# A change to a kernel

A Trainium2 kernel in raw Bass. Each change is traced through the code before it is run; then its result is given, and at the end why.

## The inputs

The reference program's inputs, by name, type and shape:

~~~text
x: float32 [4, 1024, 256]
ctx_1024: float32 [4, 77, 256]
mask_BxS2_bk0: bool [4, 77]
L0_attn_wq: float32 [1024, 256]
L0_attn_wk: float32 [1024, 256]
L0_attn_wv: float32 [1024, 256]
L0_attn_wo: float32 [256, 1024]
L0_xattn_Wq: float32 [256, 256]
L0_xattn_bq: float32 [256]
L0_xattn_Wkv: float32 [256, 512]
L0_xattn_bkv: float32 [512]
L0_xattn_Wo: float32 [256, 256]
L0_xattn_bo: float32 [256]
L0_ffn_w_red: float32 [256, 16]
L0_ffn_wg: float32 [8, 16]
L0_ffn_W1: float32 [8, 256, 512]
L0_ffn_b1: float32 [8, 512]
L0_ffn_W2: float32 [8, 512, 256]
L0_ffn_b2: float32 [8, 256]
L1_attn_W_qkv: float32 [256, 192]
L1_attn_b_qkv: float32 [192]
L1_attn_W_out: float32 [64, 256]
L1_attn_b_out: float32 [256]
L1_xattn_in_proj_weight: float32 [256, 768]
L1_xattn_in_proj_bias: float32 [768]
L1_xattn_out_proj_weight: float32 [256, 256]
L1_xattn_out_proj_bias: float32 [256]
L1_ffn_w_r: float32 [256, 1]
L1_ffn_b_r: float32 [1]
L1_ffn_W1: float32 [256, 1024]
L1_ffn_b1: float32 [1024]
L1_ffn_W2: float32 [1024, 256]
L1_ffn_b2: float32 [256]
~~~

## The kernel

This version passes the check below. Parts that the changes do not touch are left out, as marked.

~~~python
from contextlib import ExitStack
import concourse.bass as bass
from concourse import mybir
F32 = mybir.dt.float32
F32R = mybir.dt.float32r
BF16 = mybir.dt.bfloat16
I32 = mybir.dt.int32
ALU = mybir.AluOpType
ACT = mybir.ActivationFunctionType
AX = mybir.AxisListType
P = 128
D = 256
# ... lines 13 to 15 left out
        self.sems = sems
        self.count = {}
# ... lines 18 to 20 left out
    def inc(self, name, n=1):
        self.count[name] = self.count.get(name, 0) + n
    def at(self, name, back=0):
        value = self.count.get(name, 0) - back
        if self.reg is not None and self.per.get(name, 0):
            assert value > 0 or self.mute, name
            return self.reg * self.per[name] + value
        return value
# ... lines 29 to 34 left out
        self.count = dict(start)
# ... lines 36 to 39 left out
        self.count = {k: start.get(k, 0) + trips * n for k, n in per.items()}
class Writer(Tally):
    def __init__(self, nc, eng, role, sems, weights=0):
        super().__init__(sems)
        self.nc, self.eng, self.role = nc, eng, role
        self.weights = weights
    def on(self, role):
        return self.role == role and not self.mute
    def wait(self, name, value):
        if isinstance(value, int) and value <= 0:
            return
        self.eng.wait_ge(self.sems[name], value)
    def waits(self, *pairs):
        pairs = [(name, value if isinstance(value, int) else self.eng.to_reg(value)) for name, value in pairs]
        if not all(isinstance(value, int) for _, value in pairs):
            self.eng.wait_ge(self.sems["w"], self.weights)
        for name, value in pairs:
            self.wait(name, value)
    def fixed(self, value):
        return value if isinstance(value, int) else self.eng.snap(value)
# ... lines 60 to 65 left out
class Room:
    def __init__(self, nc, ctx, tag):
        self.nc, self.ctx, self.tag = nc, ctx, tag
        self.sems = []
# ... lines 70 to 73 left out
    def sb(self, name, shape, dt=F32):
        return self.ctx.enter_context(self.nc.sbuf_tensor(f"{self.tag}_{name}", shape, dt))
    def ps(self, name, shape, dt=F32):
        return self.ctx.enter_context(self.nc.psum_tensor(f"{self.tag}_{name}", shape, dt))
    def sem(self, name):
        self.sems.append(self.nc.alloc_semaphore(name=f"{self.tag}_{name}"))
        return self.sems[-1]
class Choice(Room):
    def __init__(self, nc, ctx, X, B, w_r, b_r, W1, b1, W2, b2):
        super().__init__(nc, ctx, "h")
        NT = X.shape[1]
# ... lines 85 to 87 left out
        self.w_r, self.b_r, self.W1, self.b1, self.W2, self.b2 = w_r, b_r, W1, b1, W2, b2
# ... lines 89 to 100 left out
        self.rows = self.sb("rows", [P, 2, S])
# ... lines 102 to 106 left out
        self.before = self.sb("before", [P, TB + 1])
# ... lines 108 to 112 left out
        self.at = self.sb("at", [P, NT], I32)
        self.xc = self.sb("xc", [P, 2, self.KEEP // P, D])
        self.bk = self.sb("bk", [P, NT], I32)
        self.weights = nc.dram_tensor("weights_scratch", (B, S), F32, kind="Internal").ap()
        self.apart = [nc.dram_tensor(f"chosen_in{b}", (S, D), F32, kind="Internal").ap() for b in range(B)]
        names = ["cst", "wr", "w", "pr", "wd", "col", "cnt", "selb", "sel", "pd", "at", "bk"]
        names += [f"{n}{b}" for n in ("out", "rows", "sc", "x") for b in range(B)]
        self.s = {n: self.sem(n) for n in names}
# ... lines 121 to 126 left out
        eng.affine_select(out=self.trib[:, :], in_=self.trib[:, :], compare_op=ALU.is_ge, fill=0.0, base=-1,
                          pattern=[[1, P]], channel_multiplier=-1).then_inc(self.s["cst"], 1)
        eng.tensor_copy(self.li[:, :], self.place[:, :]).then_inc(self.s["cst"], 1)
# ... lines 130 to 136 left out
    def weigh(self, w, b, k):
# ... lines 138 to 140 left out
        if w.on("vector"):
# ... lines 142 to 144 left out
            w.eng.tensor_tensor(self.prod[:, :, :], self.X[:, t:t + 2, :], self.wrow[:, :].unsqueeze(1).to_broadcast([P, 2, D]),
                                ALU.mult).then_inc(self.s["pr"], 1)
            w.eng.wait_ge(self.s["pr"], n + 1)
# ... lines 148 to 158 left out
    def read(self, w, b):
        if w.on("sync"):
# ... lines 161 to 163 left out
            w.eng.dma_start(self.rows[:, b % 2, :], self.weights[b, :].partition_broadcast(P)).then_inc(self.s[f"rows{b}"], 16)
    def count(self, w, b, t):
        n = b * self.TB + t
        if w.on("vector"):
            w.eng.wait_ge(self.s["col"], b + 1)
            w.eng.wait_ge(self.s[f"rows{b}"], 16)
# ... lines 170 to 184 left out
    def rank(self, w, b, ps):
        TB = self.TB
        w.eng.wait_ge(self.s["selb"], b + 1)
        w.eng.matmul(ps[:, 0:TB + 1], self.trib[:, :], self.selb[:, b, :], start=True, stop=False)
        for t in range(TB):
            last = w.eng.matmul(ps[:, t + 1:TB + 1], self.onesb[:, :], self.selb[:, b, t:t + 1].to_broadcast([P, TB - t]),
                                start=False, stop=t == TB - 1)
        return last
    def places(self, w, b):
        TB, k = self.TB, 5 * b
        cols = slice(b * TB, (b + 1) * TB)
        if w.on("vector"):
            w.eng.scalar_tensor_tensor(out=self.u[:, :], in0=self.li[:, :], scalar=self.before[:, TB:TB + 1],
                                       in1=self.before[:, 0:TB], op0=ALU.add, op1=ALU.subtract).then_inc(self.s["pd"], 1)
            w.eng.wait_ge(self.s["pd"], k + 1)
            w.eng.tensor_tensor(self.d0[:, :], self.before[:, 0:TB], self.u[:, :], ALU.subtract).then_inc(self.s["pd"], 1)
# ... lines 201 to 205 left out
            w.eng.tensor_copy(self.at[:, cols], self.dest[:, :]).then_inc(self.s["at"], 1)
# ... lines 207 to 211 left out
    def scatter(self, w, b, t):
        if w.on("gpsimd"):
            n = b * self.TB + t
            w.eng.wait_ge(self.s["at"], b + 1)
            w.eng.indirect_dma_start(self.apart[b], bass.IndirectOffsetOnAxis(ap=self.at[:, n:n + 1], axis=0), self.X[:, n, :], None)\
# ... lines 217 to 222 left out
def make_identity(pool, tile, sem):
    pool.memset(tile[:, :], 0.0).then_inc(sem, 1)
    pool.wait_ge(sem, 1)
    pool.affine_select(out=tile[:, :], in_=tile[:, :], compare_op=ALU.not_equal, fill=1.0, base=0,
                       pattern=[[-1, P]], channel_multiplier=1).then_inc(sem, 1)
def layer0_self_attention(nc, x, wqT, wkT, wvT, woT, y):
    TOK = x.shape[0]
    HD = 64
    SEG = wqT.shape[1] // HD
    ROWS = SEG * HD
    GH = 4
    GT = GH * HD
    NG = TOK // GT
    KC = ROWS // P
# ... lines 237 to 247 stand in the diff
        xs = m.sb("xs", [P, 2, D])
# ... lines 249 to 255 stand in the diff
        kA = m.sb("kA", [P, 2, ROWS], F32R)
        kB = m.sb("kB", [P, 2, ROWS], F32R)
        vd = m.sb("vd", [P, 2, KC, HD])
        pr = m.sb("pr", [P, RING, ROWS])
        total = m.sb("total", [P, 2, ROWS])
        nmax = m.sb("nmax", [P, 2, KC])
        nT = m.sb("nT", [KC, 2, P])
        rowmask = m.sb("rowmask", [KC, KC, P], mybir.dt.bfloat16)
        oU = m.sb("oU", [P, 512])
        turned = m.sb("turned", [P, 512])
        rec = m.sb("rec", [P, 512])
        inv = m.sb("inv", [P, 512 // 32])
        oT = m.sb("oT", [P, 2, KC, P])
        res = m.sb("res", [P, 2, D])
        bst = m.sb("bst", [P, 2, 6])
        mv = m.sb("mv", [P, 2, 2])
        rstd = m.sb("rstd", [P, 2, 4])
        zero = m.sb("zero", [P, 1])
        mhalf = m.sb("mhalf", [P, 1])
        eps = m.sb("eps", [P, 1])
        idle = m.sb("idle", [1, 1])
        psS = m.ps("psS", [P, 2, 2, 512])
        psX = m.ps("psX", [P, 2, 512])
        psO = m.ps("psO", [P, 512])
# ... lines 280 to 286 stand in the diff
            slots[0, "3d"] = slots[2, "3b"] = ("O",)
            slots[2, "3"] = ("T",)
            for n, place in enumerate(((0, "k6"), (1, "k1"), (2, "k6"), (2, "k7"))):
# ... lines 290 to 297 stand in the diff
                row, slot = w.fixed(g % NG * GT), w.fixed(g % XB)
                w.waits(("var", w.at("var")), ("mi", w.at("mi")))
                w.eng.dma_start(xg[:, bass.ds(slot, 1), :, :],
                                x[bass.ds(row, GT), :].rearrange("(t p) c -> p t c", p=P)).then_inc(sems["x"], 16)
# ... lines 302 to 313 stand in the diff
                w.wait("md", w.at("md", back[0]))
                w.wait("ma", w.at("ma", back[1]))
                if kind == "T":
                    w.wait("x", w.at("x"))
                    for cc in range(2):
                        for tt in range(2):
# ... lines 320 to 335 stand in the diff
                            last = w.eng.matmul(ps[:, :], xp[:, cc, tt * P:(tt + 1) * P], wp[:, cc, c2 * 512:(c2 + 1) * 512],
                                                start=n == 0 and cc == 0, stop=n == 2 and cc == 1)
                elif kind == "S":
                    w.wait("ad", w.at("ad", 3 if more else 0))
                    for q in range(2):
                        last = w.eng.matmul(ps[q * HD:(q + 1) * HD, :], ones[:, :], total[:, buf, q * 512:(q + 1) * 512],
                                            start=True, stop=True)
                elif kind == "O":
                    w.wait("w", 16)
                    w.wait("ot", w.at("ot"))
                    for c in range(KC):
                        last = w.eng.matmul(ps[:, 0:D], oT[:, buf, c, :], wo[:, c, :], start=c == 0, stop=c == KC - 1)
                last.then_inc(sems["mi"], 1)
            w.inc("mi")
            if kind == "T":
                if w.on("scalar"):
                    w.wait("mi", w.at("mi"))
                    w.wait("xl", w.at("xl"))
                    w.eng.activation(xT[:, :, :].rearrange("p a b -> p (a b)"), ps[:, :], ACT.Copy).then_inc(sems["ma"], 1)
                    w.eng.activation(xh[:, :, :].rearrange("p a b -> p (a b)"), ps[:, :], ACT.Copy).then_inc(sems["ma"], 1)
                if w.on("vector"):
                    w.wait("ma", w.at("ma", -2))
                    w.eng.tensor_tensor(xl[:, :, :].rearrange("p a b -> p (a b)"), xT[:, :, :].rearrange("p a b -> p (a b)"),
                                        xh[:, :, :].rearrange("p a b -> p (a b)").bitcast(F32), ALU.subtract).then_inc(sems["xl"], 1)
# ... lines 360 to 382 stand in the diff
                    w.wait("bv", w.at("bv"))
                    w.wait("mi", w.at("mi"))
                    w.eng.activation(vg[:, tt, c2 * 512:(c2 + 1) * 512], ps[:, :], ACT.Copy).then_inc(sems["ma"], 1)
            elif kind == "S":
                if w.on("vector"):
                    w.wait("mi", w.at("mi"))
                    w.eng.transpose(turned[:, :], ps[:, :]).then_inc(sems["md"], 1)
            elif kind == "O":
                if w.on("vector"):
                    w.wait("mi", w.at("mi"))
                    w.wait("yo", w.at("yo"))
                    xr = xg[:, bass.ds(G % XB, 1), buf, :].rearrange("p a c -> p (a c)")
                    w.eng.tensor_tensor(res[:, buf, :], ps[:, 0:D], xr, ALU.add).then_inc(sems["md"], 1)
            w.inc("ma" if kind in "TV" else "md")
        def moments(w, buf):
            if w.on("vector"):
                w.wait("md", w.at("md"))
                w.link(w.eng.bn_stats(bst[:, buf, :], res[:, buf, :]), "dv")
                w.eng.memset(idle[:, :], 0.0)
                w.eng.bn_aggr(mv[:, buf, :], bst[:, buf, :]).then_inc(sems["var"], 1)
# ... lines 403 to 405 left out
        def root(w, buf):
            if w.on("gpsimd"):
                w.wait("y", w.at("y"))
                w.wait("var", w.at("var"))
                w.link(w.eng.tensor_tensor(rstd[:, buf, 0:1], mv[:, buf, 1:2], eps[:, :], ALU.add), "pl")
                w.link(w.eng.tensor_tensor(rstd[:, buf, 1:2], rstd[:, buf, 0:1], mhalf[:, :], ALU.pow), "pl")
                w.link(w.eng.tensor_tensor(rstd[:, buf, 2:3], mv[:, buf, 0:1], rstd[:, buf, 1:2], ALU.mult), "pl")
                w.eng.tensor_tensor(rstd[:, buf, 3:4], zero[:, :], rstd[:, buf, 2:3], ALU.subtract).then_inc(sems["rstd"], 1)
            else:
                w.inc("pl", 3)
            w.inc("rstd")
        def norm_out(w, G, buf):
            if w.on("scalar"):
                w.wait("rstd", w.at("rstd"))
                w.eng.activation(res[:, buf, :], res[:, buf, :], ACT.Identity, bias=rstd[:, buf, 3:4],
                                 scale=rstd[:, buf, 1:2]).then_inc(sems["y"], 1)
            w.inc("y")
            if w.on("sync"):
                row = w.fixed(G * GT + buf * P)
# ... lines 425 to 441 stand in the diff
                tt, half = j // 2, j % 2
                for c2 in range(2):
                    w.eng.dma_start(vd[c2 * HD:(c2 + 1) * HD, b, :, :],
                                    vg[half * HD:(half + 1) * HD, tt, c2 * 512:(c2 + 1) * 512]
                                    .rearrange("p (k d) -> p k d", d=HD)).then_inc(sems["bv"], 16)
            w.inc("bv", 2 * 16)
        def largest(w, i, b, back=None):
            u, half = i // 2, i % 2
            if w.on("tensor"):
                if i == 0:
                    w.wait(f"a{b}", w.at(f"a{b}"))
                    w.wait("mn", w.at("mn"))
                if back is not None:
                    w.wait("md", w.at("md", back))
                w.wait("mxr", w.at("mxr", 1))
                w.eng.matmul(psX[:, half, :], qA[:, b, u * P:(u + 1) * P], kA[:, b, half * 512:(half + 1) * 512],
                             start=True, stop=True).then_inc(sems["mx"], 1)
            w.inc("mx")
            if w.on("vector"):
                w.wait("mx", w.at("mx"))
                w.eng.tensor_reduce(nmax[:, half, u:u + 1], psX[:, half, :], AX.X, ALU.max, negate=True)\
                    .then_inc(sems["mxr"], 1)
            w.inc("mxr")
        def max_rows(w, b):
            if w.on("tensor"):
                w.wait("mxr", w.at("mxr"))
                for half in range(2):
                    last = w.eng.transpose(psX[0:KC, 0, half * P:(half + 1) * P], nmax[:, half, :], ident[:, :])
                last.then_inc(sems["mt"], 1)
            w.inc("mt")
            if w.on("vector"):
                w.wait("mt", w.at("mt"))
                w.link(w.eng.tensor_copy(nT[:, 0, :], psX[0:KC, 0, 0:P]), "dv")
                w.eng.tensor_tensor(nT[:, 1, :], nT[:, 0, :], psX[0:KC, 0, P:2 * P], ALU.min).then_inc(sems["mn"], 1)
            else:
                w.inc("dv")
            w.inc("mn")
        def masked(w, b):
            if w.on("vector"):
                w.wait("mn", w.at("mn"))
                w.eng.tensor_tensor(qB[0:KC, b, :].rearrange("p (u q) -> p u q", q=P),
                                    nT[:, 1, :].unsqueeze(1).to_broadcast([KC, KC, P]), rowmask[:, :, :], ALU.mult)\
                    .then_inc(sems["mb"], 1)
            w.inc("mb")
        def scores(w, kc, b, a):
            half = kc % 2
            if w.on("tensor"):
# ... lines 489 to 492 left out
                elif kc == 0:
                    w.wait("mb", w.at("mb"))
                kt, qt = (kB, qB) if a else (kA, qA)
                for q in range(2):
                    last = w.eng.matmul(psS[:, half, q, :], kt[:, b, kc * P:(kc + 1) * P], qt[:, b, q * 512:(q + 1) * 512],
# ... lines 498 to 503 left out
            n = w.count.get("e", 0) % RING
            if w.on("scalar"):
                w.wait("s", w.at("s"))
                w.wait("pv", w.at("pv", {0: 3, 1: 2}.get(kc, 1 - kc % 2)))
# ... lines 508 to 511 left out
        def add_up(w, kc, buf):
# ... lines 513 to 515 left out
            if w.on("gpsimd"):
# ... lines 517 to 522 left out
                w.eng.tensor_tensor(total[:, buf, :], first, pr[:, n, :], ALU.add).then_inc(sems["ad"], 1)
            w.inc("ad")
        def values(w, kc, b):
            n = w.count.get("pv", 0) % RING
            if w.on("tensor"):
                if kc == 0:
                    w.wait("bv", w.at("bv"))
                    w.wait("nm", w.at("nm"))
                w.wait("e", w.at("pv", -1))
                for q in range(2):
                    last = w.eng.matmul(psO[q * HD:(q + 1) * HD, :], vd[:, b, kc, :], pr[:, n, q * 512:(q + 1) * 512],
# ... lines 534 to 536 left out
        def take_out(w):
            if w.on("scalar"):
                w.wait("pv", w.at("pv"))
                w.wait("ot", w.at("ot"))
                w.eng.activation(oU[:, :], psO[:, :], ACT.Copy).then_inc(sems["nm"], 1)
            w.inc("nm")
        def turn_back(w):
            if w.on("vector"):
                w.wait("md", w.at("md"))
# ... lines 546 to 559 left out
        def group(w, G, first=False, left=2):
            last = left == 0
            for j in range(GH):
                more = not (last and j == GH - 1)
                b, nb = j % 2, (j + 1) % 2
                old = not (first and j == 0)
                def step(i):
                    if not more:
                        return
                    before = (j - 1) % GH
                    back = None
                    if (i == 0 and (before, "3c") in SLOTS) or (i == 1 and (before, "3c") not in SLOTS):
                        back = int((before, "3d") in SLOTS and not (first and j == 1))
                    if i == 13 and (j, "2b") in SLOTS:
                        back = 0
                    largest(w, i, nb, back)
                def piece(where, bank=None, under=(0, 0)):
                    task = SLOTS.get((j, where))
                    ahead = 2 if task == ("T",) or j == 3 else 1
                    if task is None or (not old if task[0] == "O" else ahead > left):
                        return under
                    if task[0] == "O":
                        misc(w, task, G - (j == 0), 1 if j == 0 else 0, bank=bank, back=under)
                    else:
                        misc(w, task, G + ahead, (G + ahead) % 2, bank=bank, back=under)
                    return under[0] + int(task[0] in "QKO"), under[1] + {"T": 2, "V": 1}.get(task[0], 0)
                for p in range(KC // 2):
                    for kc in (2 * p, 2 * p + 1):
                        scores(w, kc, b, 0)
                        step(2 * kc)
                        scores(w, kc, b, 1)
                        add_up(w, kc, j % 2)
                        outs = j % 2 == 1 and not (first and j == 1)
                        if outs and kc == 2:
                            root(w, 1 if j == 1 else 0)
# ... lines 595 to 601 stand in the diff
                        piece(f"k{kc}")
                        if old and kc == 4:
                            turn_back(w)
                        if old and kc == 5:
                            divide(w, (j - 1) % GH)
                    if p == 1:
                        piece("1")
                    if p in (1, 2):
                        values(w, 2 * p - 2, b)
                        values(w, 2 * p - 1, b)
                        if p == 1 and old:
                            misc(w, ("S",), G, (j + 1) % 2)
                        if p == 1 and more:
                            build_v(w, (j + 1) % GH, nb)
                    if p == 2:
                        under = piece("2")
                        if w.on("tensor") and (j, "2b") in SLOTS:
                            w.wait("mxr", w.at("mxr"))
                        piece("2b", bank=psX[:, 1, :], under=under)
# ... lines 621 to 623 left out
                if more:
                    max_rows(w, nb)
                rest_first = left > 0 and SLOTS.get((j, "3"), ("T",))[0] in "QK"
                if more and not rest_first:
                    masked(w, nb)
                first_d, first_a = under = piece("3")
                if more and rest_first:
                    masked(w, nb)
                under = piece("3b", bank=psX[:, 1, :], under=under)
                if w.on("tensor") and (j, "3c") in SLOTS:
                    w.wait("mn", w.at("mn"))
                under = piece("3c", bank=psX[:, 0, :], under=under)
                piece("3d", under=(under[0] - first_d, under[1] - first_a))
                if j == 1 and not last:
                    load_x(w, G + 2)
        def walk(w):
            banks = [psS[:, i // 2, i % 2, :] for i in range(4)] + [psX[:, i, :] for i in range(2)] + [psM[:, :]]
# ... lines 641 to 656 stand in the diff
                for c2 in range(2):
                    misc(w, ("V", tt, c2), 0, 0, bank=banks[2 * tt + c2], back=(0, 2 * tt + c2))
            build_v(w, 0, 0)
            if w.role == "tensor":
                w.wait("md", w.at("md"))
            ahead = [t for t, place in zip(QK, PLACES, strict=True) if place[0] == 3]
            for i in range(2 * KC):
                largest(w, i, 0)
                if i == 3:
# ... lines 666 to 673 stand in the diff
                w.wait("md", w.at("md"))
            group(w, 0, first=True)
            w.loop(w.eng, NG - 3, lambda i: group(w, i + 1))
            group(w, NG - 2, left=1)
            group(w, NG - 1, left=0)
            misc(w, ("S",), NG - 1, 1, more=False)
            turn_back(w)
            divide(w, GH - 1)
            misc(w, ("O",), NG - 1, 1)
            moments(w, 1)
            root(w, 1)
            norm_out(w, NG - 1, 1)
            return w
        @block.sync
        def _(eng):
            w = walk(Writer(nc, eng, "sync", sems, weights=16))
# ... lines 690 to 692 left out
            make_identity(eng, ident, sems["cst"])
            eng.memset(mhalf[:, :], -0.5).then_inc(sems["cst"], 1)
            eng.memset(eps[:, :], EPS).then_inc(sems["cst"], 1)
            eng.memset(zero[:, :], 0.0).then_inc(sems["cst"], 1)
            eng.memset(rowmask[:, :, :], 0.0).then_inc(sems["cst"], 1)
            eng.wait_ge(sems["cst"], 6)
            eng.affine_select(out=rowmask[:, :, :], in_=rowmask[:, :, :], compare_op=ALU.not_equal, fill=1.0, base=0,
                              pattern=[[-1, KC], [0, P]], channel_multiplier=1).then_inc(sems["cst"], 1)
            eng.wait_ge(sems["cst"], 7)
            walk(Writer(nc, eng, "gpsimd", sems))
        @block.vector
        def _(eng):
            eng.memset(ones[:, :], 1.0).then_inc(sems["cstv"], 1)
            eng.memset(qB[0:HD, :, :].bitcast(F32), 0.0).then_inc(sems["cstv"], 1)
            eng.memset(kB[0:HD, :, :].bitcast(F32), 0.0).then_inc(sems["cstv"], 1)
            eng.wait_ge(sems["cstv"], 3)
            eng.memset(kB[0:KC, :, :].bitcast(F32), 1.0).then_inc(sems["cstv"], 1)
            eng.wait_ge(sems["cst"], 7)
# ... lines 711 to 718 stand in the diff
            walk(Writer(nc, eng, "scalar", sems))
        @block.tensor
        def _(eng):
            eng.wait_ge(sems["cst"], 2)
            eng.wait_ge(sems["cstv"], 4)
            walk(Writer(nc, eng, "tensor", sems))
def cross_attention(nc, tag, X, y, kv, w_q, b_q, w_k, b_k, w_v, b_v, w_o, b_o, mask, hall=None):
    B, TK, _ = kv.shape
    NT = X.shape[1]
    H, HD, R, NQ = 16, 16, 32, 4
    BT = 512
# ... lines 730 to 733 left out
    RB = 3
    NS = 16 * (4 if mask is not None else 3)
    K4 = NQ * TK
    with ExitStack() as ctx:
        m = Room(nc, ctx, tag)
        wq, wk = (m.sb(n, [P, 2, NQ * P]) for n in ("wq", "wk"))
        wv, wo = (m.sb(n, [P, 2, D]) for n in ("wv", "wo"))
        bq, bk = (m.sb(n, [P, NQ]) for n in ("bq", "bk"))
        bqs, bks = (m.sb(n, [P, NQ]) for n in ("bqs", "bks"))
        bv = m.sb("bv", [P, D])
# ... lines 744 to 750 left out
        mb = m.sb("mb", [TK, B])
# ... lines 752 to 754 left out
        xT = m.sb("xT", [P, 2, BT])
# ... lines 756 to 759 left out
        E = m.sb("E", [TK, 2, NQ, BT])
# ... lines 761 to 773 left out
        psS = m.ps("psS", [P, NQ, 512])
        psO = m.ps("psO", [P, 512])
        psM = m.ps("psM", [P, RB, 512])
        names = ("cst", "cstv", "x", "cx", "wk", "wq", "wv", "wo", "mi", "m0", "m1", "m2", "k", "kf", "kb", "qr", "qm", "s",
                 "ex", "pv", "tk", "dv", "ot", "xb", "var", "pl", "rstd", "y")
        sems = {n: m.sem(n) for n in names}
        block = ctx.enter_context(nc.Block())
        came = {}
        def bank(w):
            return w.count.get("mi", 0) % RB
        def turn_context(w, cc):
# ... lines 785 to 790 left out
                last.then_inc(sems["mi"], 1)
            w.inc("mi")
            if w.on("scalar"):
                w.wait("mi", w.at("mi"))
                w.eng.activation(cxT[:, cc, :], psM[:, k, 0:B * TK], ACT.Copy).then_inc(sems[f"m{k}"], 1)
            w.inc(f"m{k}")
            came["cx", cc] = (f"m{k}", w.at(f"m{k}"))
        def turn_mask(w):
# ... lines 799 to 803 left out
                last.then_inc(sems["mi"], 1)
            w.inc("mi")
            if w.on("vector"):
                w.wait("mi", w.at("mi"))
                w.eng.tensor_copy(mb[:, :], psM[0:TK, k, 0:B * P:P]).then_inc(sems[f"m{k}"], 1)
            w.inc(f"m{k}")
            came["mask"] = (f"m{k}", w.at(f"m{k}"))
        def keys(w):
            if w.on("tensor"):
                w.wait("wk", NS)
# ... lines 814 to 821 left out
            if w.on("scalar"):
                w.eng.wait_ge(sems["cstv"], 8)
# ... lines 824 to 828 left out
            if w.on("vector"):
                for c in range(NQ):
                    w.wait("kf", c + 1)
                    for i in range(4):
                        rows = slice(R * i, R * i + R)
# ... lines 834 to 841 left out
        def context_values(w, half):
            k = bank(w)
            if w.on("tensor"):
                w.wait("wv", 32)
# ... lines 846 to 851 left out
                last.then_inc(sems["mi"], 1)
            w.inc("mi")
            if w.on("vector"):
                w.wait("wv", 32)
# ... lines 856 to 871 left out
                last.then_inc(sems["mi"], 1)
# ... lines 873 to 879 left out
        def queries(w, n, c):
            k = bank(w)
            if w.on("tensor"):
                w.wait("wq", 16)
# ... lines 884 to 888 left out
                last.then_inc(sems["mi"], 1)
# ... lines 890 to 908 left out
                             kblk[:, c, b, :, :].rearrange("p i k -> p (i k)"), start=True, stop=True).then_inc(sems["mi"], 1)
# ... lines 910 to 916 left out
        def turn_max(w, n):
# ... lines 918 to 923 left out
                last.then_inc(sems["mi"], 1)
            w.inc("mi")
            if w.on("scalar"):
                w.wait("mi", w.at("mi"))
                w.wait("qm", w.at("qm"))
                w.eng.activation(nT[:, :], psM[0:H, k, :], ACT.Copy).then_inc(sems[f"m{k}"], 1)
# ... lines 930 to 935 left out
        def scores(w, n, c):
            b = n // BB
            seq = w.count.get("s", 0)
            if w.on("tensor"):
# ... lines 940 to 942 left out
                for i in range(4):
                    rows = slice(R * i, R * i + R)
# ... lines 945 to 948 left out
            if w.on("scalar"):
                w.wait("s", w.at("s"))
                w.wait("pv", seq - 1)
                out, src = (t.rearrange("p a b -> p (a b)") for t in (E[:, seq % 2, :, :], psS[0:TK, :, :]))
                if mask is not None:
                    if seq == 0:
                        w.wait(*came["mask"])
                    w.eng.activation(out, src, ACT.Exp, bias=mb[:, b:b + 1]).then_inc(sems["ex"], 1)
                else:
                    w.eng.activation(out, src, ACT.Exp).then_inc(sems["ex"], 1)
# ... lines 959 to 996 left out
        def outputs(w, n, half):
# ... lines 998 to 1008 left out
                last.then_inc(sems["mi"], 1)
# ... lines 1010 to 1026 left out
            if w.on("gpsimd"):
# ... lines 1028 to 1030 left out
                w.link(w.eng.tensor_tensor(rstd[:, half, 0, :], mv[:, half, :, 1], eps[:, :], ALU.add), "pl")
                w.link(w.eng.tensor_tensor(rstd[:, half, 1, :], rstd[:, half, 0, :], mhalf[:, :], ALU.pow), "pl")
                w.link(w.eng.tensor_tensor(rstd[:, half, 2, :], mv[:, half, :, 0], rstd[:, half, 1, :], ALU.mult), "pl")
                w.eng.tensor_tensor(rstd[:, half, 3, :], zero[:, :], rstd[:, half, 2, :], ALU.subtract).then_inc(sems["rstd"], 1)
# ... lines 1035 to 1044 left out
        def rank(w, b):
            k = bank(w)
            if w.on("tensor"):
                w.wait(f"m{k}", w.at(f"m{k}"))
                hall.rank(w, b, psM[:, k, :]).then_inc(sems["mi"], 1)
            w.inc("mi")
            if w.on("vector"):
                w.wait("mi", w.at("mi"))
                w.eng.tensor_copy(hall.before[:, :], psM[:, k, 0:hall.TB + 1]).then_inc(sems[f"m{k}"], 1)
# ... lines 1054 to 1181 left out
        def _(eng):
            eng.dma_start(cx[:, :, :], kv.rearrange("b k c -> k b c")).then_inc(sems["cx"], 16)
            eng.dma_start(wk[:, :, :], w_k.rearrange("(a p) o -> p a o", p=P)).then_inc(sems["wk"], 16)
            if y is not None:
                eng.dma_start(X[:, 0:4, :], y.rearrange("(t p) c -> p t c", p=P)[:, 0:4, :]).then_inc(sems["x"], 16)
            eng.dma_start(wv[:, :, :], w_v.rearrange("(a p) o -> p a o", p=P)).then_inc(sems["wv"], 16)
            eng.dma_start(bv[:, :], b_v.partition_broadcast(P)).then_inc(sems["wv"], 16)
# ... lines 1189 to 1197 left out
            make_identity(eng, ident, sems["cst"])
            eng.memset(mhalf[:, :], -0.5).then_inc(sems["cst"], 1)
            eng.memset(eps[:, :], EPS).then_inc(sems["cst"], 1)
            eng.memset(zero[:, :], 0.0).then_inc(sems["cst"], 1)
            eng.memset(kblk[:, :, :, :, :].rearrange("p c b i k -> p (c b i k)").bitcast(F32), 0.0).then_inc(sems["cst"], 1)
            eng.wait_ge(sems["cst"], 6)
            walk(Writer(nc, eng, "gpsimd", sems))
        @block.vector
        def _(eng):
            eng.memset(vP[:, :, :, :], 0.0).then_inc(sems["cstv"], 1)
            eng.wait_ge(sems["cstv"], 1)
            eng.memset(vP[:, :, :, HD:HD + 1], 1.0).then_inc(sems["cstv"], 1)
            eng.wait_ge(sems["cst"], 2)
            eng.tensor_reduce(sel0[:, :], ident[:, 0::R], AX.X, ALU.add).then_inc(sems["cstv"], 1)
            eng.tensor_reduce(sel17[:, :], ident[:, HD + 1::R], AX.X, ALU.add).then_inc(sems["cstv"], 1)
            eng.wait_ge(sems["wk"], NS)
            if mask is not None:
                eng.tensor_scalar(mbias[:, :, :], mraw[:, :].bitcast(mybir.dt.uint8).rearrange("p (b k) -> p b k", k=TK), FAR, None,
                                  ALU.mult).then_inc(sems["cstv"], 1)
            else:
                eng.memset(mbias[:, :, :], 0.0).then_inc(sems["cstv"], 1)
            eng.tensor_scalar(bqs[:, :], bq[:, :], SCALE, None, ALU.mult).then_inc(sems["cstv"], 1)
            eng.wait_ge(sems["cstv"], 6)
            eng.tensor_tensor(bqs[:, :], bqs[:, :], sel17[:, :].to_broadcast([P, NQ]), ALU.add).then_inc(sems["cstv"], 1)
            eng.tensor_tensor(bks[:, :], bk[:, :], sel0[:, :].to_broadcast([P, NQ]), ALU.add).then_inc(sems["cstv"], 1)
            eng.wait_ge(sems["cstv"], 8)
            eng.wait_ge(sems["cst"], 6)
            walk(Writer(nc, eng, "vector", sems))
        @block.scalar
        def _(eng):
            for t, src in ((bk, b_k), (bq, b_q)):
                eng.dma_start(t[:, :], src).then_inc(sems["wk"], 16)
            if mask is not None:
                eng.dma_start(mraw[:, :], mask.partition_broadcast(P)).then_inc(sems["wk"], 16)
            eng.dma_start(wq[:, :, :], w_q.rearrange("(a p) o -> p a o", p=P)).then_inc(sems["wq"], 16)
# ... lines 1233 to 1238 left out
            eng.wait_ge(sems["cst"], 2)
            walk(Writer(nc, eng, "tensor", sems))
GELU = ACT.Gelu
def sort_by_expert(nc, X, xT, w_red, wg, score, pos, rows, xs):
    NT = X.shape[1]
    E, G = wg.shape
    NJ = rows.shape[1]
    FILLS = 4
    PAIRS = NT // 2
    with ExitStack() as ctx:
# ... lines 1249 to 1260 left out
        mx = m.sb("mx", [P, NT])
# ... lines 1262 to 1274 left out
        at = m.sb("at", [P, NT, E])
# ... lines 1276 to 1287 left out
        sems = {n: m.sem(n) for n in names}
# ... lines 1289 to 1299 left out
        def turn(w, k):
# ... lines 1301 to 1308 left out
            dst = xT[:, :, k * 2 * P:(k + 1) * 2 * P]
            src = psT[:, k % 4, :].rearrange("p (c t) -> p c t", c=2)
# ... lines 1311 to 1344 left out
        def _(eng):
# ... lines 1346 to 1349 left out
            dst = xs.rearrange("(j p) c -> p j c", p=P)
# ... lines 1351 to 1355 left out
            make_identity(eng, ident, sems["cst"])
            eng.memset(half[:, :], 0.5).then_inc(sems["cst"], 1)
            for e in range(E):
                eng.memset(first[:, e:e + 1], float(E - e)).then_inc(sems["cst"], 1)
            eng.wait_ge(sems["cst"], C_HALF + E)
            eng.wait_ge(sems["nv"], 2)
            eng.tensor_tensor(nrm[:, 1:2], nrm[:, 0:1], half[:, :], ALU.pow).then_inc(sems["np"], 1)
            eng.memset(ones[:, :], 1.0).then_inc(sems["cst"], 1)
            eng.memset(tri[:, :], 1.0).then_inc(sems["cst"], 1)
            eng.iota(ints[:, 0:NJ], [[1, NJ]], base=0, channel_multiplier=0).then_inc(sems["cst"], 1)
            eng.iota(ints[:, NJ:NJ + NT], [[P, NT]], base=0, channel_multiplier=0).then_inc(sems["cst"], 1)
            eng.iota(ints[:, NJ + NT:], [[0, 1]], base=0, channel_multiplier=1).then_inc(sems["cst"], 1)
            eng.wait_ge(sems["cst"], C_SCAN - 1)
            eng.affine_select(out=tri[:, :], in_=tri[:, :], compare_op=ALU.is_ge, fill=0.0, base=-1,
                              pattern=[[1, P]], channel_multiplier=-1).then_inc(sems["cst"], 1)
# ... lines 1371 to 1391 left out
            eng.wait_ge(sems["cst"], C_IDENT)
# ... lines 1393 to 1472 left out
def chosen_mlp(nc, X, hall, back, out):
    B, TB, S, KEEP = hall.B, hall.TB, hall.S, hall.KEEP
# ... lines 1475 to 1477 left out
    GR = 4
    with ExitStack() as ctx:
        m = Room(nc, ctx, "f")
        ident = m.sb("ident", [P, P])
        xT = m.sb("xT", [P, 2, B * KEEP])
# ... lines 1483 to 1501 left out
        sems = {n: m.sem(n) for n in names}
# ... lines 1503 to 1601 left out
                w.link(w.eng.tensor_tensor(rs[:, q, 0, :], mv[:, q, :, 1], eps[:, :].to_broadcast([P, GR]), ALU.add), "pl")
# ... lines 1603 to 1610 left out
        def normed(w, b, k):
            q = (2 * b + k) % 2
            row = (b * TB + k * GR) * P
# ... lines 1614 to 1650 left out
            make_identity(eng, ident, sems["cst"])
            for t in range(2, TB):
                hall.scatter(w, 1, t)
            eng.memset(mhalf[:, :], -0.5).then_inc(sems["cst"], 1)
            eng.memset(eps[:, :], EPS).then_inc(sems["cst"], 1)
            eng.wait_ge(sems["cst"], 4)
# ... lines 1657 to 1741 left out
def layer1_self_attention(nc, X, xT, w_qkv, b_qkv, w_out, b_out, B):
    NT = X.shape[1]
    TB = NT // B
    S = TB * P
    HD = w_out.shape[0]
    KC = S // P
    SCALE = HD ** -0.5
    NW = 16 * 7
    with ExitStack() as ctx:
        m = Room(nc, ctx, "s")
        wq = m.sb("wq", [P, 2, HD])
# ... lines 1753 to 1762 left out
        pr = m.sb("pr", [P, 2, S])
# ... lines 1764 to 1780 left out
        psS = m.ps("psS", [P, 2, 2, 512])
# ... lines 1782 to 1785 left out
        sems = {n: m.sem(n) for n in names}
        block = ctx.enter_context(nc.Block())
        came = {}
        def bank(w):
# ... lines 1790 to 1798 left out
                last.then_inc(sems["mi"], 1)
# ... lines 1800 to 1807 left out
                                         bias=bq[r, :]).then_inc(sems["ch"], 1)
# ... lines 1809 to 1827 left out
                last.then_inc(sems["mi"], 1)
# ... lines 1829 to 1832 left out
                w.eng.activation(kA[0:HD, d, cols], psX[0:HD, k, :], ACT.Identity, bias=bkv[0:HD, :]).then_inc(sems["ch"], 1)
# ... lines 1834 to 1853 left out
                last.then_inc(sems["mi"], 1)
# ... lines 1855 to 1869 left out
                             start=True, stop=True).then_inc(sems["mi"], 1)
# ... lines 1871 to 1892 left out
                w.eng.transpose(psX[0:16, k, 0:P], m16[:, :].bitcast(F32), ident[:, :]).then_inc(sems["mi"], 1)
# ... lines 1894 to 1962 left out
                last.then_inc(sems["mi"], 1)
# ... lines 1964 to 1983 left out
                w.link(w.eng.tensor_tensor(rstd[:, h, 0, :], mv[:, h, :, 1], eps[:, :], ALU.add), "pl")
# ... lines 1985 to 2082 left out
        def _(eng):
            src = w_qkv.rearrange("(a p) o -> p a o", p=P)
# ... lines 2085 to 2128 left out
def expert_mlps(nc, xs, rows, W, os):
    NJ = rows.shape[1]
    SLOTS = 8
    LW = W.shape[1]
# ... lines 2133 to 2135 left out
    with ExitStack() as ctx:
        m = Room(nc, ctx, "e")
        ident = m.sb("ident", [P, P])
        wt = m.sb("wt", [P, SLOTS, LW])
        at = m.sb("at", [P, SLOTS, 1], I32)
        xg = m.sb("xg", [P, SLOTS, D])
        xT = m.sb("xT", [P, 2, 2, P])
# ... lines 2143 to 2154 left out
        def load(w, j, slot):
            if w.on("sync"):
                row = w.fixed(j * P)
# ... lines 2158 to 2173 left out
        def turn(w, slot):
            par = slot % 2
# ... lines 2176 to 2187 left out
        def up(w, slot, ahead=0):
            par = slot % 2
# ... lines 2190 to 2202 left out
        def turn_up(w, slot, later):
            par = slot % 2
# ... lines 2205 to 2219 left out
        def down(w, j, slot, later):
            par = slot % 2
# ... lines 2222 to 2234 left out
            if w.on("sync"):
                row = w.fixed(j * P)
# ... lines 2237 to 2239 left out
        def tile(w, j, slot, left=SLOTS):
            par = slot % 2
# ... lines 2242 to 2293 left out
def add_experts(nc, X, xT, score, pos, os, hall):
    NT = X.shape[1]
    GR = 4
    NG = NT // GR
    with ExitStack() as ctx:
# ... lines 2299 to 2357 left out
        def turn(w, j):
            for h in range(2):
                bank = 2 * (j % 2) + h
# ... lines 2361 to 2369 left out
                dst = xT[:, :, n * 2 * P:(n + 1) * 2 * P]
                src = psT[:, bank, :].rearrange("p (c t) -> p c t", c=2)
# ... lines 2372 to 2423 left out
def two_layers(nc, a, out):
    B, TK, _ = a["ctx"].shape
    TOK = a["x"].shape[0]
    NT = TOK // P
    E = a["L0_ffn_W"].shape[0] // P
    y = nc.dram_tensor("y_scratch", (TOK, D), F32, kind="Internal").ap()
    NJ = (NT + E - 1 + 7) // 8 * 8
# ... lines 2431 to 2433 left out
    with nc.sbuf_tensor("X", [P, NT, D], F32) as X, nc.sbuf_tensor("score", [P, NT], F32) as score, \
            nc.sbuf_tensor("pos", [P, NT], I32) as pos, nc.sbuf_tensor("rows", [P, NJ, 2], I32) as rows:
        cross_attention(nc, "c0", X, y, a["ctx"], *[a["L0_xattn_" + n] for n in ("Wq", "bq", "Wk", "bk", "Wv", "bv", "Wo", "bo")],
                        a["mask"])
        with nc.sbuf_tensor("xT0", [P, 2, TOK], F32) as xT:
            sort_by_expert(nc, X, xT, a["L0_ffn_w_red"], a["L0_ffn_wg"], score, pos, rows, sorted_in)
        expert_mlps(nc, sorted_in, rows, a["L0_ffn_W"], sorted_out)
        with ExitStack() as ctx:
            hall = Choice(nc, ctx, X, B, *[a["L1_ffn_" + n] for n in ("w_r", "b_r", "W1", "b1", "W2", "b2")])
            with nc.sbuf_tensor("xT1", [P, 2, TOK], F32) as xT:
# ... lines 2444 to 2448 left out
def kernel(**inputs):
# ... lines 2450 to 2476 left out
    w1, b1, w2, b2 = (i["L0_ffn_" + n] for n in ("W1", "b1", "W2", "b2"))
    E = w1.shape[0]
# ... lines 2479 to 2491 left out
~~~

## The check

Each version is built for the chip and then run in the instruction-level simulator with its race detector on. The run must end, and the outputs must be finite and agree with the reference within bounds. A version can fail by a data race, a semaphore race, a deadlock, NaN or inf, wrong values, a read of memory that it has not written, or a refusal by the build. The simulator fills memory that was never written with NaN and refuses most reads of bytes that still belong to an earlier tile.

## Change 1, to the kernel above

~~~diff
--- before.py
+++ after.py
@@ -237,11 +237,10 @@
     SCALE = HD ** -0.5
     RING = 4
     XB = 3
+    PIECES = 4
     with ExitStack() as ctx:
         m = Room(nc, ctx, "a")
-        wq = m.sb("wq", [P, 2, SEG * HD])
-        wk = m.sb("wk", [P, 2, SEG * HD])
-        wvh, wvl = (m.sb(n, [P, 2, SEG * HD], F32R) for n in ("wvh", "wvl"))
+        wqh, wql, wkh, wkl, wvh, wvl = (m.sb(n, [P, 2, SEG * HD], F32R) for n in ("wqh", "wql", "wkh", "wkl", "wvh", "wvl"))
         wo = m.sb("wo", [P, KC, D])
         ident = m.sb("ident", [P, P])
         ones = m.sb("ones", [P, HD])
@@ -249,7 +248,9 @@
         xg = m.sb("xg", [P, XB, 2, D])
         xT = m.sb("xT", [P, 2, GT])
         xh, xl = (m.sb(n, [P, 2, GT], F32R) for n in ("xh", "xl"))
-        qhi, qlo, khi, klo = (m.sb(n, [P, 2, GH, 512], F32R) for n in ("qhi", "qlo", "khi", "klo"))
+        ph, pl = (m.sb(n, [P, PIECES, GT], F32R) for n in ("ph", "pl"))
+        qhi, qlo, khi, klo = (nc.dram_tensor("a_" + n, (NG * GH * P, 512), F32, kind="Internal").ap()
+                              for n in ("qhi", "qlo", "khi", "klo"))
         vg = m.sb("vg", [P, 2, 2 * 512])
         qA = m.sb("qA", [P, 2, ROWS], F32R)
         qB = m.sb("qB", [P, 2, ROWS], F32R)
@@ -280,7 +281,7 @@
         psM = m.ps("psM", [P, 512])
         names = ("cst", "cstv", "wq", "wk", "wv", "w", "x", "mi", "md", "ma", "xl", "wh", "wl", "mn", "ch", "a0", "a1", "b0", "b1", "bv", "mx", "mxr", "mt", "mb", "s", "e",
                  "ad", "pv", "nm", "rec", "ot", "var", "pl", "rstd", "y", "yo", "dv")
-        sems = {n: m.sem(n) for n in names}
+        sems = {n: m.sem(n) for n in names + tuple(f"so{n}" for n in range(PIECES))}
         block = ctx.enter_context(nc.Block())
         def task_list():
             slots = dict(zip(PLACES, QK, strict=True))
@@ -290,8 +291,8 @@
                 slots[place] = ("V", n // 2, n % 2)
             return slots
         QK = [("Q", c) for c in range(KC)] + [("K", c) for c in range(KC)]
-        PLACES = [(3, "1"), (3, "3"), (3, "3b"), (3, "3c"), (3, "3d"), (0, "1"), (0, "3"), (0, "3b"),
-                  (1, "1"), (1, "3"), (1, "3b"), (1, "3c"), (1, "3d"), (2, "1"), (2, "2"), (2, "2b")]
+        PLACES = [(3, "1"), (3, "3"), (3, "3b"), (3, "3c"), (3, "3d"), (0, "1"), (0, "2"), (0, "2b"), (0, "3"), (0, "3b"),
+                  (1, "1"), (1, "3"), (1, "3b"), (1, "3c"), (1, "3d"), (2, "1")]
         SLOTS = task_list()
         def load_x(w, g):
             if w.on("sync"):
@@ -302,12 +303,7 @@
                 w.eng.dma_start(xs[:, :, :], x[bass.ds(row, GT), :].rearrange("(t p) c -> p t c", p=P))\
                     .then_inc(sems["x"], 16)
             w.inc("x", 32)
-        def taken(w):
-            w.wait("a0", w.at("a0", 8 * 16))
-            w.wait("b0", w.at("b0", 4 * 16))
-            w.wait("a1", w.at("a1"))
-            w.wait("b1", w.at("b1"))
-        def misc(w, what, G, buf, more=True, bank=None, back=(0, 0), fresh=False):
+        def misc(w, what, G, buf, more=True, bank=None, back=(0, 0)):
             kind = what[0]
             ps = psM if bank is None else bank
             if w.on("tensor"):
@@ -320,16 +316,18 @@
                             last = w.eng.transpose(ps[:, (2 * cc + tt) * P:(2 * cc + tt + 1) * P],
                                                    xs[:, tt, cc * P:(cc + 1) * P], ident[:, :])
                 elif kind in "QK":
-                    wt = wq if kind == "Q" else wk
+                    hi, lo = (wqh, wql) if kind == "Q" else (wkh, wkl)
                     c = what[1]
-                    if what == ("Q", 0) or what == ("K", 0):
-                        w.wait("w" + kind.lower(), 16)
-                    for cc in range(2):
-                        last = w.eng.matmul(ps[:, 0:GT], wt[:, cc, c * P:(c + 1) * P], xT[:, cc, :],
-                                            start=cc == 0, stop=cc == 1)
+                    w.wait("xl", w.at("xl"))
+                    if c == 0:
+                        w.wait("wl", 1 if kind == "Q" else 2)
+                    for n, (wp, xp) in enumerate(((hi, xh), (hi, xl), (lo, xh))):
+                        for cc in range(2):
+                            last = w.eng.matmul(ps[:, 0:GT], wp[:, cc, c * P:(c + 1) * P], xp[:, cc, :],
+                                                start=n == 0 and cc == 0, stop=n == 2 and cc == 1)
                 elif kind == "V":
                     _, tt, c2 = what
-                    w.wait("wl", 1)
+                    w.wait("wl", 3)
                     w.wait("xl", w.at("xl"))
                     for n, (xp, wp) in enumerate(((xh, wvh), (xh, wvl), (xl, wvh))):
                         for cc in range(2):
@@ -360,23 +358,23 @@
                 w.inc("xl")
                 w.inc("ma")
             elif kind in "QK":
-                hi, lo = (qhi, qlo) if kind == "Q" else (khi, klo)
-                c = what[1]
-                src = ps[:, 0:GT].rearrange("p (h t) -> p h t", t=HD)
-                def dst(t):
-                    v = t[:, bass.ds(buf, 1), :, c * HD:(c + 1) * HD]
-                    return v.rearrange("p b h t -> p (b h) t")
+                n = w.count.get("ch", 0) % PIECES
                 if w.on("scalar"):
-                    if what == ("Q", 0) and not fresh:
-                        taken(w)
                     w.wait("mi", w.at("mi"))
-                    w.eng.activation(dst(hi), src, ACT.Copy).then_inc(sems["ch"], 1)
+                    w.wait(f"so{n}", w.at(f"so{n}"))
+                    w.eng.activation(ph[:, n, :], ps[:, 0:GT], ACT.Copy).then_inc(sems["ch"], 1)
                 w.inc("ch")
                 if w.on("vector"):
-                    if what == ("Q", 0) and not fresh:
-                        taken(w)
                     w.wait("ch", w.at("ch"))
-                    w.eng.tensor_tensor(dst(lo), src, dst(hi).bitcast(F32), ALU.subtract).then_inc(sems["md"], 1)
+                    w.eng.tensor_tensor(pl[:, n, :], ps[:, 0:GT], ph[:, n, :].bitcast(F32), ALU.subtract)\
+                        .then_inc(sems["md"], 1)
+                if w.on("sync"):
+                    c, row = what[1], w.fixed(G * (GH * P))
+                    w.waits(("md", w.at("md", -1)))
+                    for t, src in ((qhi, ph), (qlo, pl)) if kind == "Q" else ((khi, ph), (klo, pl)):
+                        w.eng.dma_start(t[bass.ds(row, GH * P), c * HD:(c + 1) * HD].rearrange("(h p) t -> p h t", p=P),
+                                        src[:, n, :].bitcast(F32).rearrange("p (h t) -> p h t", t=HD)).then_inc(sems[f"so{n}"], 16)
+                w.inc(f"so{n}", 2 * 16)
             elif kind == "V":
                 _, tt, c2 = what
                 if w.on("scalar"):
@@ -425,17 +423,16 @@
                 w.waits(("y", w.at("y")))
                 w.eng.dma_start(y[bass.ds(row, P), :], res[:, buf, :]).then_inc(sems["yo"], 16)
             w.inc("yo", 16)
-        def build(w, gbuf, j, b):
+        def build(w, G, j, b):
             if w.on("sync"):
-                gbuf = w.fixed(gbuf)
-                w.waits(("md", w.at("md")), ("s", w.at("s")))
+                row = w.fixed(G * (GH * P) + j * P)
+                w.waits(("s", w.at("s")), *((f"so{n}", w.at(f"so{n}")) for n in range(PIECES)))
                 for t, rows, src, n in ((qA, 0, qhi, "a"), (kA, 0, khi, "a"), (qA, HD, qhi, "a"), (kA, HD, klo, "a"),
                                         (kB, HD, khi, "b"), (qB, HD, qlo, "b")):
-                    for par in range(2):
-                        w.eng.dma_start(t[rows:rows + HD, b, par * 512:(par + 1) * 512].bitcast(F32),
-                                        src[par * HD:(par + 1) * HD, bass.ds(gbuf, 1), j, :].bitcast(F32)).then_inc(sems[f"{n}{b}"], 16)
-            w.inc(f"a{b}", 8 * 16)
-            w.inc(f"b{b}", 4 * 16)
+                    w.eng.dma_start(t[rows:rows + HD, b, :].bitcast(F32).rearrange("p (s n) -> p s n", n=512),
+                                    src[bass.ds(row, P), :].rearrange("(s p) n -> p s n", p=HD)).then_inc(sems[f"{n}{b}"], 16)
+            w.inc(f"a{b}", 4 * 16)
+            w.inc(f"b{b}", 2 * 16)
         def build_v(w, j, b):
             if w.on("sync"):
                 w.waits(("ma", w.at("ma")), ("pv", w.at("pv", 1)))
@@ -595,7 +592,7 @@
                         if outs and kc == 5:
                             norm_out(w, G - (j == 1), 1 if j == 1 else 0)
                         if kc == KC - 1 and not (last and j >= 2):
-                            build(w, (G + (j + 2) // GH) % 2, (j + 2) % GH, b)
+                            build(w, G + (j + 2) // GH, (j + 2) % GH, b)
                         step(2 * kc + 1)
                         if outs and kc == 1:
                             moments(w, 1 if j == 1 else 0)
@@ -641,16 +638,18 @@
             load_x(w, 0)
             misc(w, ("T",), 0, 0)
             load_x(w, 1)
+            weights = ((wqh, wql, pr[:, 0:2, :]), (wkh, wkl, pr[:, 2:4, :]), (wvh, wvl, total[:, :, :]))
             for i in range(2 * KC):
-                if i == KC and w.on("scalar"):
-                    w.wait("wv", 16)
-                    w.eng.activation(wvh[:, :, :], pr[:, 0:2, :], ACT.Copy).then_inc(sems["wh"], 1)
-                if i == KC and w.on("vector"):
-                    w.wait("wv", 16)
-                    w.wait("wh", 1)
-                    w.eng.tensor_tensor(wvl[:, :, :], pr[:, 0:2, :], wvh[:, :, :].bitcast(F32), ALU.subtract)\
-                        .then_inc(sems["wl"], 1)
-                misc(w, ("QK"[i // KC], i % KC), 0, 0, bank=banks[i % 7], back=(min(i, 6), 0), fresh=True)
+                if i in (0, 3, KC):
+                    n = (0, 3, KC).index(i)
+                    hi, lo, full = weights[n]
+                    if w.on("scalar"):
+                        w.wait(("wq", "wk", "wv")[n], 16)
+                        w.eng.activation(hi[:, :, :], full, ACT.Copy).then_inc(sems["wh"], 1)
+                    if w.on("vector"):
+                        w.wait("wh", n + 1)
+                        w.eng.tensor_tensor(lo[:, :, :], full, hi[:, :, :].bitcast(F32), ALU.subtract).then_inc(sems["wl"], 1)
+                misc(w, ("QK"[i // KC], i % KC), 0, 0, bank=banks[i % 7], back=(min(i, 6), 0))
             build(w, 0, 0, 0)
             build(w, 0, 1, 1)
             for tt in range(2):
@@ -666,8 +665,7 @@
                     misc(w, ("T",), 1, 1)
                 if i >= 5 and i % 2 and ahead:
                     n = (i - 5) // 2
-                    misc(w, ahead.pop(0), 1, 1, bank=psS[:, n // 2, n % 2, :] if n < 4 else psM[:, :], back=(min(n, 4), 0),
-                         fresh=True)
+                    misc(w, ahead.pop(0), 1, 1, bank=psS[:, n // 2, n % 2, :] if n < 4 else psM[:, :], back=(min(n, 4), 0))
             max_rows(w, 0)
             masked(w, 0)
             if w.role == "tensor":
@@ -711,8 +709,8 @@
             walk(Writer(nc, eng, "vector", sems))
         @block.scalar
         def _(eng):
-            for t, src, n in ((wq, wqT, "wq"), (wk, wkT, "wk"), (pr[:, 0:2, :], wvT, "wv")):
-                eng.dma_start(t if n == "wv" else t[:, :, :], src.rearrange("(a p) o -> p a o", p=P)).then_inc(sems[n], 16)
+            for t, src, n in ((pr[:, 0:2, :], wqT, "wq"), (pr[:, 2:4, :], wkT, "wk"), (total[:, :, :], wvT, "wv")):
+                eng.dma_start(t, src.rearrange("(a p) o -> p a o", p=P)).then_inc(sems[n], 16)
             eng.dma_start(wo[:, :, :], woT.rearrange("(c p) e -> p c e", p=P)).then_inc(sems["w"], 16)
             eng.preload_act_table(ACT.Exp)
             eng.wait_ge(sems["cstv"], 4)
~~~

### Trace

1. The diff, in order.
   - Weights: `wq`, `wk` become F32R pairs `wqh, wql, wkh, wkl`.
   - Q/K pieces: `qhi, qlo, khi, klo` move from SBUF to DRAM. Rings `ph`, `pl` (`[P, 4, 256]`) and semaphores `so0..so3` are new.
   - `PLACES`: two tasks move from (2,"2"), (2,"2b") to (0,"2"), (0,"2b"), and the order shifts.
   - `misc`: `taken` and `fresh` go. Q/K become six matmuls over `xh`, `xl`. Evacuation goes to `ph`/`pl`, then two stores from sync.
   - `build`: reads DRAM and waits on `so*`; counts a 128→64, b 64→32.
   - `walk`: three weight splits staged in `pr[:,0:2]`, `pr[:,2:4]`, `total`; the scalar queue's loads match.

2. Space and shapes. `KC=ROWS//P` and 512-column slices by `c*HD` give KC=8, ROWS=1024. Two 8 KiB weights become four, +16 KiB. Four 16 KiB tensors leave, −64. The rings add 8. The net is −40 KiB per partition. `pr[:, 0:2, :]` and `total` are `[P,2,1024]`, equal to the weight shape.

3. Who writes the new weights before the first read? At i=0, scalar waits `wq` 16 and writes `wqh` (wh=1). Vector does `w.wait("wh", n + 1)` and writes `wql` (wl=1). Tensor for Q0 waits `wl` 1. At i=3 the K pair gives wl=2, which K0 (i=8) waits. At i=8 the V pair gives wl=3, which V waits. Only scalar increments wh and only vector wl, so the counts are unambiguous.

4. Could an exp overwrite `pr` staging while vector still reads it? Scalar's exp does `w.wait("s", ...)`. That score follows, on tensor's in-order matmul stream, the V matmuls that waited `wl` 3. Vector's three reads are then complete. `total` is first written by gpsimd in `add_up`, whose wait lines are left out; it sums `pr` made by those exps, so its data come later than wl 3. No printed line opens a gap.

5. `xh`/`xl` now have Q/K readers. The next T makes scalar wait `mi` at T's own matmul, later than every earlier Q/K/V matmul, before `xh` changes. Vector waits `ma` at −2 before `xl`, so it follows scalar's writes. Q/K wait `xl` at the current count, which also proves `xh` done because vector read it.
   T for G+2 sits at (2,"3"). Q0..Q4 for G+2 come at j=3, the rest in the next group: Q5,Q6,Q7,K0,K1 at j=0, K2..K6 at j=1, K7 at (2,"1"). V ends at (2,"k7"). All precede that group's T.

6. Ring reuse. n is `ch` count mod 4: pieces 0..3 use slots 0..3. Piece 4 on scalar waits `so0` at 32, both stores of piece 0. Vector writes `pl[n]` only after `ch`, hence after that wait too. Prologue count: 16+5=21; group 0 brings 37, slot 1. A trip adds 16, divisible by 4, so the static slot stays right; each `so` gains 4·32=128 per trip. Only full totals are waited, as the Trainium skill's DMA page requires for completion.

7. The store's wait is `w.at("md", -1)` before `w.inc("md")`, so it names this very piece's vector increment. Vector waited `ch`, so both `ph` and `pl` are written.

8. DRAM indices. A store writes row G·512+h·128+p, columns c·64..c·64+63. `build` takes rows G·512+j·128 for 128 rows, split `(s p)` with p=64 into `[64,2,512]`. Old code copied partitions par·64.. into columns par·512.., the same mapping. The six copies match 4 on a, 2 on b: 64 and 32.
   Are all columns there? The build of (G+1, j=0) is at j=2, kc=7; K7 was at (2,"1"), after p=1. Its store is earlier on sync and all four `so` counts are waited. The prologue build follows all 16 pieces. Different G use different rows, so no later store hits a row being read. The dropped `md` wait protected only the old SBUF pieces, now covered by `so`; the `s` wait remains for qA/kA/qB/kB.

9. Moved PSUM slots. At j=0 after p=2, Q6 goes to `psM`, waiting md and ma in full, which covers S and Q5. Q7 goes to `psX[:,1,:]` with under=(1,0); tensor first waits `mxr` in full, so steps up to i=11 are reduced. Step 12 uses half 0. Step 13 uses half 1; since (0,"2b") is in SLOTS, back=0 and it waits md in full, past Q7's evacuation. V at k6 on `psM` waits md fully. The sets at "3", "3b", "3c", "3d" keep the same keys, so the `back` arithmetic for i=0 and 1 is unchanged. At j=2 without "2b", `psX` half 1 is only used by `largest` until "3b".
   In the prologue, i=7 returns to bank 0 and waits md 7−6=1, piece 0's release.

10. Can the loop scalar → so → sync → md → vector → ch → scalar close? The store for a piece waits on its own md. Scalar waits only for the store four pieces back, issued earlier on sync. `build` waits counts already emitted in the common walk, `build_v` and `load_x` likewise. Every wait points backward in one walk order, so no cycle forms.

11. Legality and values. Vector and ScalarE read PSUM and write SBUF; one PSUM input per vector op. DMA touches SBUF and DRAM only. F32R operands match on both sides of each matmul. Both engines read the same bank only in sequence, by `ch`. The three products drop only lo·lo, the form V already uses, so error stays small. `n` in the tensor branch is reassigned before `so{n}` is used. Left-out lines 489 to 492 wait on the score side; an old count constant there cannot be checked. More snapped values on sync per trip may strain registers.

12. Weighing: the riskiest new access is `build` reading DRAM just stored by another DMA, closed by waiting every `so{n}` at its full count. No printed line yields a fault, so a pass is forecast; the residue is register use on sync and rounding.

Verdict before the run: it passes the check (chance of passing: 82 in 100).

### Result

The version passed the check. It also gave the right result on a Trainium2 chip.

## Why change 1 passed

A near version failed with a semaphore race:

~~~text
SemaphoreRace: Activation (I-2532) waits for semaphore $106 a_so >= 32, which can be met by SP (I-58) (incremented it to 16), SP (I-59) (incremented it to 32) and also by SP (I-64) (incremented it to 80), SP (I-65) (incremented it to 96): on hardware the wait may pass after either.
~~~

From that version to this one:

~~~diff
--- before.py
+++ after.py
@@ -280,7 +280,7 @@
         psO = m.ps("psO", [P, 512])
         psM = m.ps("psM", [P, 512])
-        names = ("cst", "cstv", "wq", "wk", "wv", "w", "so", "x", "mi", "md", "ma", "xl", "wh", "wl", "mn", "ch", "a0", "a1", "b0", "b1", "bv", "mx", "mxr", "mt", "mb", "s", "e",
+        names = ("cst", "cstv", "wq", "wk", "wv", "w", "x", "mi", "md", "ma", "xl", "wh", "wl", "mn", "ch", "a0", "a1", "b0", "b1", "bv", "mx", "mxr", "mt", "mb", "s", "e",
                  "ad", "pv", "nm", "rec", "ot", "var", "pl", "rstd", "y", "yo", "dv")
-        sems = {n: m.sem(n) for n in names}
+        sems = {n: m.sem(n) for n in names + tuple(f"so{n}" for n in range(PIECES))}
         block = ctx.enter_context(nc.Block())
         def task_list():
@@ -362,5 +362,5 @@
                 if w.on("scalar"):
                     w.wait("mi", w.at("mi"))
-                    w.wait("so", w.at("so", (PIECES - 1) * 2 * 16))
+                    w.wait(f"so{n}", w.at(f"so{n}"))
                     w.eng.activation(ph[:, n, :], ps[:, 0:GT], ACT.Copy).then_inc(sems["ch"], 1)
                 w.inc("ch")
@@ -374,6 +374,6 @@
                     for t, src in ((qhi, ph), (qlo, pl)) if kind == "Q" else ((khi, ph), (klo, pl)):
                         w.eng.dma_start(t[bass.ds(row, GH * P), c * HD:(c + 1) * HD].rearrange("(h p) t -> p h t", p=P),
-                                        src[:, n, :].bitcast(F32).rearrange("p (h t) -> p h t", t=HD)).then_inc(sems["so"], 16)
-                w.inc("so", 2 * 16)
+                                        src[:, n, :].bitcast(F32).rearrange("p (h t) -> p h t", t=HD)).then_inc(sems[f"so{n}"], 16)
+                w.inc(f"so{n}", 2 * 16)
             elif kind == "V":
                 _, tt, c2 = what
@@ -427,5 +427,5 @@
             if w.on("sync"):
                 row = w.fixed(G * (GH * P) + j * P)
-                w.waits(("so", w.at("so")), ("s", w.at("s")))
+                w.waits(("s", w.at("s")), *((f"so{n}", w.at(f"so{n}")) for n in range(PIECES)))
                 for t, rows, src, n in ((qA, 0, qhi, "a"), (kA, 0, khi, "a"), (qA, HD, qhi, "a"), (kA, HD, klo, "a"),
                                         (kB, HD, khi, "b"), (qB, HD, qlo, "b")):
~~~

The ring reuse was the easiest place to break. Scalar may rewrite `ph[:, n, :]` only after both stores of the piece four back have landed, while later stores are already in flight.

`w.wait(f"so{n}", w.at(f"so{n}"))` keeps it right. A slot's next two stores depend on `ch` and then `md`, which follow this very wait. So nothing beyond the awaited total can reach `so{n}`. For piece 4 that is 32 on `so0`, from piece 0's two stores alone.

The near version put all stores on one `so` and waited `w.at("so", (PIECES - 1) * 2 * 16)`. At piece 4 that is 128 − 96 = 32. The message names I-58 and I-59 (to 16 and 32) but also I-64 and I-65 (to 80 and 96). Two stores per piece make the latter pair likely piece 2's, which nothing holds back until piece 0's stores land. Their increments could therefore meet 32 while piece 0's data was still being read.

The deciding rule is in the message and in the Trainium skill's DMA page: two DMAs in flight on one semaphore can fill each other's count. So each in-flight slot needs its own unless the wait counts its increments too, in full, or they are ordered after the wait or after the increments that the wait counts. `build` in turn waits all four totals before reading DRAM. The near version on a chip: not run.

The trace in hindsight. Step 6 decided it: slot 0 waits 32 on `so0`, and "Only full totals are waited" holds because slot reuse follows that wait through `ch` and `md`. Recounted: 21 pieces after the prologue, 37 after group 0, 16 per trip, 128 per `so` per trip. Step 6 did not spell out why later stores cannot add to the same semaphore; steps 7 and 10 supply the parts.

Steps 4 and 11 leaned on left-out lines, `add_up` and the start of `scores`. The pass, with the right result on the chip, settles both, along with the residue that step 12 named, register use on sync and rounding.

To carry over. When stores drain a ring of staging slots, check that each reuse wait names a semaphore that no other in-flight slot's DMA can raise unless the wait counts that increment too, in full, or it is ordered after the wait or after the increments that the wait counts, and that a reader of the stored DRAM is ordered after every store whose bytes it reads has landed, as `build` is here by waiting all four totals.
